# A change to a kernel

A Trainium2 kernel in raw Bass. Each change is traced through the code before it is run; then its result is given, and at the end why.

## The inputs

From the reference program:

~~~python
kernel_name = 'mk_hybrid_d2_jaxref_r4_c755e7'
~~~

The reference program's inputs, by name, type and shape:

~~~text
L0_attn_a_x: float32 [4, 1024, 256]
L0_attn_a_ln_g: float32 [256]
L0_attn_a_ln_b: float32 [256]
L0_attn_a_W_in: float32 [256, 1024]
L0_attn_a_conv_w: float32 [512, 1, 4]
L0_attn_a_conv_b: float32 [512]
L0_attn_a_W_xproj: float32 [512, 48]
L0_attn_a_W_dt: float32 [16, 512]
L0_attn_a_b_dt: float32 [512]
L0_attn_a_A_log: float32 [512, 16]
L0_attn_a_D: float32 [512]
L0_attn_a_W_out: float32 [512, 256]
L0_attn_b_w: float32 [256]
L0_attn_b_u: float32 [256]
L0_attn_b_rk: float32 [256]
L0_attn_b_rv: float32 [256]
L0_attn_b_rr: float32 [256]
L0_attn_b_crk: float32 [256]
L0_attn_b_crr: float32 [256]
L0_attn_b_Wk: float32 [256, 256]
L0_attn_b_Wv: float32 [256, 256]
L0_attn_b_Wr: float32 [256, 256]
L0_attn_b_Wck: float32 [1024, 256]
L0_attn_b_Wcv: float32 [256, 1024]
L0_attn_b_Wcr: float32 [256, 256]
L0_attn_b_ln1_g: float32 [256]
L0_attn_b_ln1_b: float32 [256]
L0_attn_b_ln2_g: float32 [256]
L0_attn_b_ln2_b: float32 [256]
L0_ffn_W_router: float32 [8, 256]
L0_ffn_b_router: float32 [8]
L0_ffn_experts_inter: float32 [8, 256, 1024]
L0_ffn_experts_out: float32 [8, 1024, 256]
L1_attn_a_A_log: float32 [256, 16]
L1_attn_a_D_param: float32 [256]
L1_attn_a_W_delta: float32 [256, 256]
L1_attn_a_b_delta: float32 [256]
L1_attn_a_W_B: float32 [256, 16]
L1_attn_a_W_C: float32 [256, 16]
L1_attn_a_W_router: float32 [256, 4]
L1_attn_a_Wg: float32 [4, 256, 512]
L1_attn_a_Wu: float32 [4, 256, 512]
L1_attn_a_Wd: float32 [4, 512, 256]
L1_attn_a_wn_exp: float32 [4, 512]
L1_attn_a_norm_w: float32 [256]
L1_attn_b_wq: float32 [256, 64]
L1_attn_b_bq: float32 [64]
L1_attn_b_wqc: float32 [64, 128]
L1_attn_b_bqc: float32 [128]
L1_attn_b_wqr: float32 [256, 128]
L1_attn_b_bqr: float32 [128]
L1_attn_b_wkv: float32 [256, 64]
L1_attn_b_bkv: float32 [64]
L1_attn_b_wkr: float32 [256, 128]
L1_attn_b_bkr: float32 [128]
L1_attn_b_wkc: float32 [64, 128]
L1_attn_b_bkc: float32 [128]
L1_attn_b_wv: float32 [64, 256]
L1_attn_b_bv: float32 [256]
L1_attn_b_wo: float32 [256, 256]
L1_attn_b_bo: float32 [256]
L1_ffn_Wr: float32 [256, 16]
L1_ffn_Wg: float32 [16, 256, 128]
L1_ffn_Wu: float32 [16, 256, 128]
L1_ffn_Wd: float32 [16, 128, 256]
L1_ffn_Sg: float32 [256, 256]
L1_ffn_Su: float32 [256, 256]
L1_ffn_Sd: float32 [256, 256]
~~~

## The kernel

This version passes the check below. Parts that the changes do not touch are left out, as marked.

~~~python
import itertools
from contextlib import ExitStack
import numpy as np
import concourse.bass as bass
from concourse import mybir
F32, BF16, I32 = mybir.dt.float32, mybir.dt.bfloat16, mybir.dt.int32
ACT, ALU, AX = mybir.ActivationFunctionType, mybir.AluOpType, mybir.AxisListType
P = 128
NB, L, D = 4, 1024, 256
T_ALL = NB * L
NT = T_ALL // P
DT = D // P
CH = 512
NC = T_ALL // CH
TPC = CH // P
CPB = L // CH
LN_EPS = 1e-5
BAR_B_MAX, H_MAX = 10.0, 10000.0
class Engine:
    def __init__(self, eng, name, stack, nc):
        self.e, self.n, self.seen = eng, 0, {}
        self.sem = stack.enter_context(nc.semaphore("done_" + name))
    def did(self, inst):
        self.n += 1
        inst.then_inc(self.sem, 1)
        return (self.sem, self.n)
    def wait(self, *marks):
        for m in marks:
            if m is None:
                continue
            if type(m) is list:
                self.wait(*m)
                continue
            sem, value = m
            if self.seen.get(sem.name, 0) < value:
                self.e.wait_ge(sem, value)
                self.seen[sem.name] = value
    def own(self):
        return (self.sem, self.n)
class Core:
    def __init__(self, nc, stack):
        self.nc, self.stack = nc, stack
        self.V = Engine(nc.vector, "vector", stack, nc)
        self.S = Engine(nc.scalar, "scalar", stack, nc)
        self.G = Engine(nc.gpsimd, "gpsimd", stack, nc)
        self.T = Engine(nc.tensor, "tensor", stack, nc)
        self.Q = Engine(nc.sync, "sync", stack, nc)
        self.streams, self.stage = {}, 0
        self.chunk_marks = [None] * NC
        self.owed, self.pending = False, None
    def dma(self, queue, out, in_, stream):
        return self.count(queue.e.dma_start(out, in_), stream)
    def count(self, inst, stream):
        if stream not in self.streams:
            self.streams[stream] = [self.stack.enter_context(self.nc.semaphore("dma_" + stream)), 0]
        s = self.streams[stream]
        s[1] += 16
        inst.then_inc(s[0], 16)
        return (s[0], s[1])
    def x_ready(self, c):
        if self.pending is not None:
            self.chunk_marks[c] = self.pending.through(TPC * (c + 1))
        return self.chunk_marks[c]
    def prefetch(self, n=1):
        if self.pending is not None:
            self.pending.prefetch(n)
    def x_is_ready(self):
        self.chunk_marks, self.pending = [self.V.own()] * NC, None
    def start_combine(self, M, ring=TPC):
        if self.owed:
            self.pending, self.owed = Combine(self, M, self.X, ring), False
    def barrier(self):
        marks = [e.own() for e in (self.V, self.S, self.G, self.T) if e.n]
        marks += [(s[0], s[1]) for s in self.streams.values()]
        for e in (self.V, self.S, self.G, self.T, self.Q):
            e.wait(*marks)
class Memory:
    def __init__(self, K):
        self.K, self.stack = K, ExitStack()
        K.stage += 1
        self.tag = f"s{K.stage}_"
    def sb(self, name, shape, dt=F32):
        return self.stack.enter_context(self.K.nc.sbuf_tensor(self.tag + name, shape, dt))
    def ps(self, name, shape, dt=F32):
        return self.stack.enter_context(self.K.nc.psum_tensor(self.tag + name, shape, dt))
    def free(self):
        self.K.barrier()
        self.stack.close()
def mid(ap, n):
    p, c = ap.shape
    return ap.unsqueeze(1).to_broadcast([p, n, c])
def last(ap, n):
    p, a = ap.shape
    return ap.unsqueeze(2).to_broadcast([p, a, n])
def layernorm_stats(K, M, src, n, wait, eps=LN_EPS):
    V, G = K.V, K.G
    st, mv, ve, rs = M.ln
    V.wait(wait)
    for i in range(n):
        V.did(V.e.bn_stats(st[:, i, :], src[:, i, :]))
    V.wait(V.own())
    for i in range(n):
        V.did(V.e.bn_aggr(mv[:, i, :], st[:, i, :]))
    V.wait(V.own())
    G.wait(V.did(V.e.tensor_scalar(ve[:, 0:n], mv[:, 0:n, 1], eps, None, ALU.add)))
    return G.did(G.e.tensor_tensor(rs[:, 0:n], ve[:, 0:n], K.neghalf[:, 0:n], ALU.pow))
def layernorm_apply(K, M, src, dst, n, stats):
    V = K.V
    st, mv, ve, rs = M.ln
    V.wait(stats)
    for i in range(n):
        V.did(V.e.tensor_scalar(dst[:, i, :], src[:, i, :], mv[:, i, 0:1], rs[:, i:i + 1],
                                ALU.subtract, ALU.mult))
    return V.own()
def layernorm_tiles(K, M, src, dst, n, wait):
    return layernorm_apply(K, M, src, dst, n, layernorm_stats(K, M, src, n, wait))
class Statistics:
    def __init__(self, M, i):
        self.ln = (M.sb(f"ln_stats{i}", [P, TPC, 6]), M.sb(f"ln_meanvar{i}", [P, TPC, 2]),
                   M.sb(f"ln_vareps{i}", [P, TPC]), M.sb(f"ln_rstd{i}", [P, TPC]))
def ln_buffers(M, n):
    M.ln = (M.sb("ln_stats", [P, n, 6]), M.sb("ln_meanvar", [P, n, 2]),
            M.sb("ln_vareps", [P, n]), M.sb("ln_rstd", [P, n]))
class Bank:
    def __init__(self, ap):
        self.ap, self.free = ap, None
def rotation(banks):
    turns = itertools.cycle(banks)
    return lambda: next(turns)
class Scan:
    AHEAD, RING = 2, 3
    def __init__(self, K, M, nd, ns):
        self.K, self.M, self.nd, self.ns = K, M, nd, ns
        self.dA = [M.sb(f"dA{i}", [P, nd, CH]) for i in range(self.RING)]
        self.dBu = [M.sb(f"dBu{i}", [P, nd, CH]) for i in range(self.RING)]
        self.Bb = [M.sb(f"Bb{i}", [P, CH]) for i in range(self.RING)]
        self.carry = M.sb("carry", [P, ns, nd])
        self.Bps = M.ps("B_rows", [P, CH])
        self.Cps = M.ps("C_rows", [P, CH])
        self.y = [M.ps(f"y_sum{i}", [P, CH]) for i in range(nd)]
        self.b_copied = self.y_free = None
        self.dbu_done, self.decayed, self.scanned, self.c_made, self.weighed, self.summed, self.b_marks = {}, {}, {}, {}, {}, {}, {}
    def rows_b(self, g, BC3, sel, ready):
        n, r, S, T = g % self.ns, g % self.RING, self.K.S, self.K.T
        T.wait(ready, self.b_copied)
        b_made = T.did(T.e.matmul(self.Bps[:], sel[:, n, :], BC3, start=True, stop=True))
        before = g - self.RING
        S.wait(b_made, self.dbu_done.get(before), self.scanned.get(before))
        self.b_copied = self.b_marks[g] = S.did(S.e.activation(self.Bb[r][:], self.Bps[:], ACT.Copy))
    def inputs(self, g, dt, dtu, A, ready):
        nd, n, r, S, G = self.nd, g % self.ns, g % self.RING, self.K.S, self.K.G
        before = g - self.RING
        S.wait(ready, self.scanned.get(before))
        for d in range(nd):
            S.did(S.e.activation(self.dA[r][:, d, :], dt[:, d, :], ACT.Exp, scale=A[:, d, n:n + 1]))
        self.decayed[g] = S.own()
        G.wait(ready, self.b_marks[g], self.summed.get(before))
        self.dbu_done[g] = G.did(G.e.tensor_tensor(self.dBu[r][:], dtu, mid(self.Bb[r][:], nd), ALU.mult))
    def rows_c(self, g, BC3, sel, ready):
        T, n = self.K.T, g % self.ns
        T.wait(ready, self.weighed.get(g - 1))
        self.c_made[g] = T.did(T.e.matmul(self.Cps[:], sel[:, 16 + n, :], BC3, start=True, stop=True))
    def scan(self, g, general=None):
        nd, V = self.nd, self.K.V
        c, n, r = g // self.ns, g % self.ns, g % self.RING
        V.wait(self.decayed[g], self.dbu_done[g])
        for d in range(nd):
            V.did(V.e.tensor_tensor_scan(
                self.dBu[r][:, d, :], self.dA[r][:, d, :], self.dBu[r][:, d, :],
                0.0 if c % CPB == 0 else self.carry[:, n, d:d + 1], ALU.mult, ALU.add))
        if general is not None:
            general(self, r, n, c)
        self.scanned[g] = V.own()
    def weigh(self, g):
        nd, V, n, r = self.nd, self.K.V, g % self.ns, g % self.RING
        V.wait(self.scanned[g])
        V.did(V.e.tensor_copy(self.carry[:, n, :], self.dBu[r][:, :, CH - 1]))
        V.wait(self.c_made[g], V.own())
        self.weighed[g] = V.did(V.e.tensor_tensor(
            self.dBu[r][:], self.dBu[r][:], mid(self.Cps[:], nd), ALU.mult))
    def total(self, g):
        T, n, r = self.K.T, g % self.ns, g % self.RING
        T.wait(self.weighed[g])
        if n == 0:
            T.wait(self.y_free)
        for d in range(self.nd):
            T.did(T.e.matmul(self.y[d][:], self.K.ident[:], self.dBu[r][:, d, :],
                             start=n == 0, stop=n == self.ns - 1))
        self.summed[g] = T.own()
def run_scan(sc, front, take_y, back, operands, general=None):
    n_side = sum(1 for _ in front(0))
    last_side = sc.ns - 1 - sc.AHEAD
    n_total = NC * sc.ns
    def rows_b(g):
        dt, dtu, BC3, A, sel, ready = operands(g // sc.ns)
        sc.rows_b(g, BC3, sel, ready)
    def rows_c(g):
        dt, dtu, BC3, A, sel, ready = operands(g // sc.ns)
        sc.rows_c(g, BC3, sel, ready)
    def inputs(g):
        dt, dtu, BC3, A, sel, ready = operands(g // sc.ns)
        sc.inputs(g, dt, dtu, A, ready)
# ... lines 203 to 205 left out
    rows_c(0)
    for c in range(NC):
        side = itertools.chain(back(c - 1) if c else (), front(c + 1) if c + 1 < NC else ())
        pairs = -(-(n_side + 6) // 2)
        for n in range(sc.ns):
# ... lines 211 to 234 left out
            if ahead:
                inputs(g + sc.AHEAD)
    take_y(NC - 1)
    for _ in back(NC - 1):
        pass
def split3(K, src, dst, rest, ready):
    V = K.V
    V.wait(ready)
    V.wait(V.did(V.e.tensor_copy(dst[0:96, :], src[0:96, :])))
    V.did(V.e.tensor_tensor(rest[32:64, :], src[32:64, :], dst[32:64, :], ALU.subtract))
    V.wait(V.did(V.e.tensor_tensor(rest[64:96, :], src[64:96, :], dst[64:96, :], ALU.subtract)))
    V.did(V.e.tensor_copy(dst[32:64, :], rest[32:64, :]))
    V.wait(V.did(V.e.tensor_copy(dst[64:96, :], rest[64:96, :])))
    V.wait(V.did(V.e.tensor_tensor(rest[64:96, :], rest[64:96, :], dst[64:96, :], ALU.subtract)))
    return V.did(V.e.tensor_copy(dst[64:96, :], rest[64:96, :]))
def mamba_stage(K, W):
    V, S, G, T, Q = K.V, K.S, K.G, K.T, K.Q
    X = K.X
    DI, NS, R = 512, 16, 16
    ND = DI // P
    M = Memory(K)
# ... lines 256 to 263 left out
    A = M.sb("A", [P, ND, NS])
# ... lines 265 to 300 left out
    def front(c):
# ... lines 302 to 310 left out
        K.x_written[c] = added = V.did(V.e.tensor_tensor(x4, x4, xn[:], ALU.add))
        yield
        yield
        h_ready = layernorm_apply(K, M, xn, xn, TPC, [stats, added])
        yield
        for k in range(DT):
            f = pick()
            T.wait(h_ready, f.free)
            for i in range(TPC):
                T.did(T.e.transpose(f.ap[:, i * P:(i + 1) * P], xn[:, i, k * P:(k + 1) * P], K.ident[:]))
            made = T.own()
            yield
            S.wait(made, st["hT_free"])
            f.free = hT_ready = S.did(S.e.activation(hT[:, k, :], f.ap[:], ACT.Identity,
                                                     bias=lnv[:, k, 1:2], scale=lnv[:, k, 0:1]))
            yield
        V.wait(st["hist"])
        if c % CPB:
            hist = V.did(V.e.tensor_copy(uraw[:, :, 0:3], uraw[:, :, CH:CH + 3]))
        else:
            hist = V.did(V.e.memset(uraw[:, :, 0:3], 0.0))
        for step in range(2 * ND):
            d, is_z = step // 2, step % 2
            e = d + ND * is_z
            f = pick()
            T.wait(hT_ready, f.free)
            for k in range(DT):
                T.did(T.e.matmul(f.ap[:], w_in[:, k, e * P:(e + 1) * P], hT[:, k, :],
                                 start=k == 0, stop=k == DT - 1))
            made = T.own()
            yield
            S.wait(made, hist, st["chunk_done"][r])
            f.free = S.did(S.e.activation(zs[r][:, d, :] if is_z else uraw[:, d, 3:3 + CH], f.ap[:], ACT.Copy))
            if not is_z:
                S.wait(f.free, st["u_free"])
                tapped = S.did(S.e.activation(cv[:, d, :], uraw[:, d, 0:CH], ACT.Identity,
                                              bias=vec[:, d, 4:5], scale=vec[:, d, 0:1]))
                yield
                continue
            V.wait(tapped)
            for t in range(1, 4):
                V.wait(V.did(V.e.scalar_tensor_tensor(cv[:, d, :], uraw[:, d, t:t + CH], vec[:, d, t:t + 1],
                                                      cv[:, d, :], ALU.mult, ALU.add)))
            yield
        st["hT_free"] = T.own()
        st["hist"] = V.own()
        S.wait(st["hist"], S.own())
        S.did(S.e.activation(u[r][:], cv[:], ACT.Silu))
        S.did(S.e.activation(zs[r][:], zs[r][:], ACT.Silu))
        st["u_free"] = S.own()
        yield
        yield
        f = pick()
        T.wait(st["u_free"], f.free)
        for k in range(ND):
            T.did(T.e.matmul(f.ap[0:96, :], w_bc[:, k, :, :].rearrange("p a b -> p (a b)"), u[r][:, k, :],
                             start=k == 0, stop=k == ND - 1))
        made = T.own()
        yield
        split_done = f.free = split3(K, f.ap, BC3[r], rest, [made, st["chunk_done"][r]])
        yield
        f = pick()
        T.wait(f.free)
        for k in range(ND):
            T.did(T.e.matmul(f.ap[0:R, :], w_dtr[:, k, :], u[r][:, k, :], start=k == 0, stop=k == ND - 1))
        made = T.own()
        yield
        S.wait(made)
        f.free = rank_ready = S.did(S.e.activation(dtr[:], f.ap[0:R, :], ACT.Copy))
        yield
        ab = cv
        for d in range(ND):
            f = pick()
            T.wait(f.free, rank_ready)
            T.did(T.e.matmul(f.ap[:], w_dt[:, d * P:(d + 1) * P], dtr[:], start=True, stop=True))
            made = T.own()
            yield
            S.wait(made, st["u_free"])
            absolute = S.did(S.e.activation(ab[:, d, :], f.ap[:], ACT.Abs, bias=vec[:, d, 5:6]))
            V.wait(absolute)
            relu = V.did(V.e.tensor_scalar(dt[r][:, d, :], f.ap[:], vec[:, d, 5:6], 0.0, ALU.add, ALU.max))
            f.free = [absolute, relu]
            yield
        S.wait(S.own())
        S.wait(S.did(S.e.activation(ab[:], ab[:], ACT.Exp, scale=-1.0)))
        S.did(S.e.activation(ab[:], ab[:], ACT.Ln, bias=1.0))
        yield
        yield
        V.wait(S.own(), V.own())
        made = V.did(V.e.tensor_tensor(dt[r][:], dt[r][:], ab[:], ALU.add))
        st["u_free"] = made
        G.wait(made)
        st["ready"][r] = [G.did(G.e.tensor_tensor(dtu[r][:], dt[r][:], u[r][:], ALU.mult)), made, split_done]
        yield
    def take_y(c):
        r = c % 2
        V.wait(sc.summed[(c + 1) * NS - 1])
        for d in range(ND):
            V.did(V.e.scalar_tensor_tensor(u[r][:, d, :], u[r][:, d, :], vec[:, d, 6:7], sc.y[d][:],
                                           ALU.mult, ALU.add))
        sc.y_free = V.own()
    def back(c):
# ... lines 413 to 430 left out
        st["chunk_done"][r] = [T.own(), V.own()]
    K.x_written = [None] * NC
    run_scan(sc, front, take_y, back, lambda c: (dt[c % 2], dtu[c % 2][:], BC3[c % 2][:], A, sel, st["ready"][c % 2]))
    K.x_is_ready()
    M.free()
SLOT_TILES = 80
SLOTS = SLOT_TILES * P
ZERO_ROW = SLOTS
DROPPED = 1 << 20
def channel_major(K, xn, xT, bank, ready, free):
    S, T = K.S, K.T
    marks = []
    for k in range(DT):
        f = bank()
        T.wait(ready, f.free)
        for i in range(TPC):
            T.did(T.e.transpose(f.ap[:, i * P:(i + 1) * P], xn[:, i, k * P:(k + 1) * P], K.ident[:]))
        S.wait(T.own(), free)
        f.free = S.did(S.e.activation(xT[:, k, :], f.ap[:], ACT.Copy))
        marks.append(f.free)
    return marks
class Routing:
    def __init__(self, K, M, E, capacity=None):
        self.K, self.M, self.E, self.cap = K, M, E, capacity
# ... lines 455 to 468 left out
        self.rev = M.sb("reversed_iota", [P, E])
        self.ones = M.sb("route_ones", [P, E])
        if capacity is None:
            self.ej = M.sb("tile_compare", [P, SLOT_TILES, E])
            self.ef = M.sb("tile_expert_f", [P, SLOT_TILES])
            self.tile_expert = M.sb("tile_expert", [P, SLOT_TILES], I32)
    def run(self, made, bias=None, normalise=False):
        K, E = self.K, self.E
        V, S, T = K.V, K.S, K.T
        p, a, b, red, fl = self.p, self.a, self.b, self.red, self.fl
        ranks = ExitStack()
        self.within = ranks.enter_context(K.nc.psum_tensor(self.M.tag + "rank_within_tile", [P, NT, E], F32))
        self.totals = ranks.enter_context(K.nc.psum_tensor(self.M.tag + "tile_totals", [P, NT, E], F32))
        def v(inst):
            V.wait(V.did(inst))
# ... lines 484 to 522 left out
        if self.cap is None:
            v(V.e.tensor_scalar(self.keep[:], mid(K.iota[:, 0:NT], E), float(P), None, ALU.mult))
            v(V.e.tensor_tensor(count[:], last(self.cum[:, :, NT - 1], NT), self.keep[:], ALU.is_gt))
            v(V.e.tensor_reduce(self.nt[:], count[:], AX.X, ALU.add))
            v(V.e.memset(self.ones[:], 1.0))
            v(V.e.tensor_tensor_scan(self.end[:], self.ones[:], self.nt[:], 0.0, ALU.mult, ALU.add))
            v(V.e.tensor_tensor(self.ej[:], last(K.iota[:, 0:SLOT_TILES], E), mid(self.end[:], SLOT_TILES), ALU.is_ge))
            v(V.e.tensor_reduce(self.ef[:], self.ej[:], AX.X, ALU.add))
# ... lines 531 to 567 left out
    def scatter(self, rows, routed):
        K, G = self.K, self.K.G
        G.wait(routed, K.sorted_read)
        for t in range(NT):
            for i in range(2):
                done = K.count(G.e.indirect_dma_start(
                    K.sorted_in, bass.IndirectOffsetOnAxis(ap=self.scatter_to[i][:, t:t + 1], axis=0),
                    rows[:, t, :], None, bounds_check=SLOTS - 1, oob_is_err=False), "scatter")
        return done
class Combine:
    def __init__(self, K, M, into, ring=4):
        self.K, self.into, self.ring, self.at = K, into, ring, 0
        self.got = [[M.sb(f"gathered{i}_{j}", [P, D]) for j in range(2)] for i in range(ring)]
        self.used, self.arrived, self.gathered = [None] * ring, {}, 0
        self.prefetch(ring)
    def prefetch(self, n):
        for t in range(self.gathered, min(self.gathered + n, self.at + self.ring, NT)):
            self.gather(t)
    def gather(self, t):
        G, s = self.K.G, t % self.ring
        self.gathered = t + 1
        G.wait(self.used[s])
        for i in range(2):
            self.arrived[t] = self.K.count(G.e.indirect_dma_start(
                self.got[s][i][:], None, self.K.sorted_out,
                bass.IndirectOffsetOnAxis(ap=self.K.pick_row[i][:, t:t + 1], axis=0),
                bounds_check=SLOTS, oob_is_err=False), f"gather{s}")
    def through(self, end, ready=None):
        V, step = self.K.V, min(self.ring, TPC)
# ... lines 597 to 611 left out
def moe0_stage(K, W):
    V, S, G, T, Q = K.V, K.S, K.G, K.T, K.Q
    E, I = 8, 1024
    CAP = -(-T_ALL * 5 // (4 * E))
    CT = CAP // P
    KI = I // P
    M = Memory(K)
    lns = [Statistics(M, i) for i in range(2)]
    R = Routing(K, M, E, CAP)
# ... lines 621 to 631 left out
    def load_expert(e):
        r = e % 2
        Q.wait(freed[r])
        K.dma(Q, w_in[r][:], W["L0_ffn_experts_inter"][e].rearrange("(k p) i -> p k i", p=P), f"expert{r}")
        return K.dma(Q, w_out[r][:], W["L0_ffn_experts_out"][e].rearrange("(k p) i -> p k i", p=P), f"expert{r}")
# ... lines 637 to 640 left out
    stats = layernorm_stats(K, lns[0], K.X[:, 0:TPC, :], TPC, K.x_ready(0))
    for c in range(NC):
        r = c % 2
        tiles = slice(TPC * c, TPC * (c + 1))
        if c + 1 < NC:
            ahead = layernorm_stats(K, lns[1 - r], K.X[:, TPC * (c + 1):TPC * (c + 2), :], TPC, K.x_ready(c + 1))
        normed = layernorm_apply(K, lns[r], K.X[:, tiles, :], xn[:, tiles, :], TPC, stats)
# ... lines 648 to 661 left out
    HALF = CAP // 2
# ... lines 663 to 665 left out
    def load_rows(e):
        r = e % 2
        Q.wait(rows_free[r])
        rows_here[r] = K.dma(Q, rows[r][:], K.sorted_in[e * CAP:(e + 1) * CAP, :].rearrange("(t p) c -> p t c", p=P), f"rows{r}")
# ... lines 670 to 728 left out
    K.sorted_read = [rows_here[0], rows_here[1]]
    K.owed = True
    M.free()
def do(E, issue, *marks):
    E.wait(*marks)
    return E.did(issue())
def run_lanes(chunk, n, skew, lanes=2):
    active, started, since = [], 0, skew
    while active or started < n:
        if started < n and len(active) < lanes and since >= skew:
            active.append(chunk(started))
            started += 1
            since = 0
        since += 1
        for g in list(active):
            if next(g, "end") == "end":
                active.remove(g)
class Lane:
    def __init__(self, ln, xn, hh, xa, mx, pp, aa, m0, k, v, sr, kw, ea, eb, rr, d1, scr):
        self.ln, self.done = ln, None
        self.xn, self.hh, self.xa, self.mx, self.pp, self.aa, self.m0 = xn, hh, xa, mx, pp, aa, m0
        self.k, self.v, self.sr, self.kw, self.ea, self.eb, self.rr = k, v, sr, kw, ea, eb, rr
        self.d1, self.scr = d1, scr
def rwkv_stage(K, W):
    V, S, G, T, Q = K.V, K.S, K.G, K.T, K.Q
    X = K.X
    HID = 4 * D
    KH = HID // P
    NEG = -1e38
    M = Memory(K)
# ... lines 759 to 770 left out
    MIX = {"k": 2, "v": 3, "r": 4, "ck": 5, "cr": 6}
# ... lines 772 to 777 left out
    def lane(i):
        shapes = {n: [P, TPC, D] for n in ("xn", "hh")}
        shapes.update({n: [P, DT, 1 + CH] for n in ("xa", "mx", "pp", "aa")})
        shapes.update({n: [P, DT, CH] for n in ("m0", "k", "v", "sr", "kw", "ea", "eb", "rr", "d1")})
        shapes["scr"] = [P, 2, D]
        ln = tuple(M.sb(f"l{i}_{n}", sh) for n, sh in (("st", [P, TPC, 6]), ("mv", [P, TPC, 2]),
                                                       ("ve", [P, TPC]), ("rs", [P, TPC])))
        return Lane(ln, **{n: M.sb(f"l{i}_{n}", sh) for n, sh in shapes.items()})
# ... lines 786 to 790 left out
    def to_channels(src, dst, gain, bias, ready, free):
        marks = []
        for k in range(DT):
            f = for_transposes()
            T.wait(ready, f.free)
            for i in range(TPC):
                T.did(T.e.transpose(f.ap[:, i * P:(i + 1) * P], src[:, i, k * P:(k + 1) * P], K.ident[:]))
            f.free = do(S, lambda: S.e.activation(dst[:, k, 1:], f.ap[:], ACT.Identity,
                                                  bias=vec[:, k, bias:bias + 1], scale=vec[:, k, gain:gain + 1]),
                        T.own(), free)
            marks.append(f.free)
        return marks
    def mix_before(xa, dst, kind, ready, free):
        m = MIX[kind]
        for k in range(DT):
            mark = do(S, lambda: S.e.activation(dst[:, k, :], xa[:, k, 0:CH], ACT.Copy, scale=omr[:, k, m:m + 1]),
                      ready, free)
        return mark
    def mix_now(xa, dst, kind, ready):
        m = MIX[kind]
        for k in range(DT):
            mark = do(V, lambda: V.e.scalar_tensor_tensor(
                dst[:, k, :], xa[:, k, 1:], vec[:, k, m:m + 1], dst[:, k, :], ALU.mult, ALU.add), ready)
        return mark
    prev = {}
    carry = {n: [M.sb(f"carry_{n}{i}", [P, DT, 1]) for i in range(2)] for n in ("xa", "mx", "rr", "pp", "aa", "xb")}
    def start_column(name, buf, c, value, free=None):
        if c % CPB == 0:
            return do(V, lambda: V.e.memset(buf[:, :, 0:1], value), free)
        return do(V, lambda: V.e.tensor_copy(buf[:, :, 0:1], carry[name][(c - 1) % 2][:]), prev[name], free)
    def save_column(name, ap, c, ready):
        prev[name] = do(V, lambda: V.e.tensor_copy(carry[name][c % 2][:], ap), ready)
    def chunk(c):
        b = lanes[c % 2]
        x4 = X[:, TPC * c:TPC * (c + 1), :]
# ... lines 826 to 842 left out
        for kind, to in (("k", b.m0), ("v", b.ea), ("r", b.eb)):
# ... lines 844 to 846 left out
        for kind, to in (("k", b.m0), ("v", b.ea), ("r", b.eb)):
# ... lines 848 to 866 left out
        for f, d, to, of, mark in made:
# ... lines 868 to 944 left out
        save_column("xb", b.mx[:, :, CH:], c, list(xb_ready))
        xb_ready.append(col)
        begun_k = mix_before(b.mx, b.m0, "ck", xb_ready, read)
        begun_r = mix_before(b.mx, b.k, "cr", xb_ready, d1)
        yield
        mk = mix_now(b.mx, b.m0, "ck", [begun_k] + xb_ready)
        mr = mix_now(b.mx, b.k, "cr", [begun_r] + xb_ready)
        yield
        made, relu, sq = {}, {}, {}
        for h in range(KH + 2):
            if h >= 2:
                sq[h - 2] = do(V, lambda: V.e.tensor_tensor(kc[:, h - 2, :], kc[:, h - 2, :], kc[:, h - 2, :], ALU.mult),
                               relu[h - 2])
            if 1 <= h <= KH:
                f, mark = made[h - 1]
                relu[h - 1] = f.free = do(S, lambda: S.e.activation(kc[:, h - 1, :], f.ap[:], ACT.Relu), mark, kc_free[0])
            if h < KH:
                f = for_products()
                T.wait(mk, f.free)
                for k in range(DT):
                    T.did(T.e.matmul(f.ap[:], w_ck[:, k, h * P:(h + 1) * P], b.m0[:, k, :],
                                     start=k == 0, stop=k == DT - 1))
                made[h] = (f, T.own())
            yield
        scr_free, gate = [None, None], {}
        for i in range(TPC + 2):
            if i >= 2:
                f, scr = made[i - 2][0], b.scr[:, i % 2, :]
                prod = f.free = do(V, lambda: V.e.tensor_tensor(scr, scr, f.ap[:, D:2 * D], ALU.mult), gate[i - 2])
                scr_free[i % 2] = do(V, lambda: V.e.tensor_tensor(x4[:, i - 2, :], x4[:, i - 2, :], scr, ALU.add), prod, grown)
            if 1 <= i <= TPC:
                f, mark = made[i - 1]
                gate[i - 1] = do(S, lambda: S.e.activation(b.scr[:, (i - 1) % 2, :], f.ap[:, 0:D], ACT.Sigmoid),
                                 mark, scr_free[(i - 1) % 2])
            if i < TPC:
                f = for_output()
                T.wait(mr, sq[KH - 1], f.free)
                for k in range(DT):
                    T.did(T.e.matmul(f.ap[:, 0:D], b.k[:, k, i * P:(i + 1) * P], w["cr"][:, k, :],
                                     start=k == 0, stop=k == DT - 1))
                for h in range(KH):
                    T.did(T.e.matmul(f.ap[:, D:2 * D], kc[:, h, i * P:(i + 1) * P], w_cv[:, h, :],
                                     start=h == 0, stop=h == KH - 1))
                made[i] = (f, T.own())
                kc_free[0] = T.own()
            yield
        b.done = [V.own(), S.own(), G.own(), T.own()]
    SKEW = 20
    run_lanes(chunk, NC, SKEW)
    K.x_is_ready()
    M.free()
def expert_tiles(K, M, R, E, F, w_gu, w_d, routed, scattered, rms=False):
    V, S, G, T, Q = K.V, K.S, K.G, K.T, K.Q
    FK = F // P
    n_tiles = 2 * NT + E
    wide = 2 * F > CH
    RING = 4
    rows = [M.sb(f"rows{i}", [P, D]) for i in range(RING)]
    xT = [M.sb(f"rowsT{i}", [P, DT, P]) for i in range(2)]
    act = [M.sb(f"act{i}", [P, F]) for i in range(2)]
    mid_ = [M.sb(f"mid{i}", [P, F]) for i in range(2)]
    midT = [M.sb(f"midT{i}", [P, FK, P]) for i in range(2)]
    out = [M.sb(f"result{i}", [P, D]) for i in range(RING)]
    sq = M.sb("squares", [P, F])
    ss = [M.sb(f"sum_squares{i}", [P, 1]) for i in range(4)]
    rs = [M.sb(f"inverse_rms{i}", [P, 1]) for i in range(4)]
    if wide:
        tb = [Bank(M.ps("transposed", [P, CH]))]
        gb = [Bank(M.ps(f"gate_up{i}", [P, 2 * CH])) for i in range(2)]
        hb = [Bank(M.ps("mid_transposed", [P, CH]))]
        ob = [Bank(M.ps("result_sum", [P, CH]))]
    else:
        tb, gb, hb, ob = ([Bank(M.ps(f"{n}{i}", [P, CH])) for i in range(n_b)]
                          for n, n_b in (("transposed", 1), ("gate_up", 2), ("mid_transposed", 1), ("result_sum", 1)))
    gu_flat = w_gu[:].rearrange("p e k f -> p (e k f)")
    d_flat = w_d[:].rearrange("p e k c -> p (e k c)")
    rows_here, rows_free = {}, [None] * RING
    xT_ready, xT_free, mid_ready, mid_free, midT_ready, midT_free = {}, [None] * 2, {}, [None] * 2, {}, [None] * 2
    rs_ready, stored, expert = {}, [None] * RING, {}
    Q.wait(scattered)
    T.wait(routed)
    def load(j):
        Q.wait(rows_free[j % RING])
        rows_here[j] = K.dma(Q, rows[j % RING][:], K.sorted_in[j * P:(j + 1) * P, :], f"rows{j % RING}")
    def transpose(j):
        b = tb[j % len(tb)]
        T.wait(rows_here[j], b.free)
        for k in range(DT):
            T.did(T.e.transpose(b.ap[:, k * P:(k + 1) * P], rows[j % RING][:, k * P:(k + 1) * P], K.ident[:]))
        rows_free[j % RING] = T.own()
        b.free = xT_ready[j] = do(S, lambda: S.e.activation(
            xT[j % 2][:], b.ap[:, 0:DT * P].rearrange("p (k q) -> p k q", k=DT), ACT.Copy), T.own(), xT_free[j % 2])
    def up(j):
        b = gb[j % len(gb)]
        expert[j] = T.e.value_load(R.tile_expert[0:1, j:j + 1], min_val=0, max_val=E - 1)
        T.wait(xT_ready[j], b.free)
# ... lines 1041 to 1058 left out
    def turn(j):
        b = hb[j % len(hb)]
        T.wait(mid_ready[j], b.free)
        for k in range(FK):
            T.did(T.e.transpose(b.ap[:, k * P:(k + 1) * P], mid_[j % 2][:, k * P:(k + 1) * P], K.ident[:]))
        mid_free[j % 2] = T.own()
        b.free = midT_ready[j] = do(V, lambda: V.e.tensor_copy(
            midT[j % 2][:], b.ap[:, 0:F].rearrange("p (k q) -> p k q", k=FK)), T.own(), midT_free[j % 2])
# ... lines 1067 to 1095 left out
    K.sorted_read = [rows_here[j] for j in range(n_tiles - RING, n_tiles)]
    return stored
def ssm1_stage(K, W):
    V, S, G, T, Q = K.V, K.S, K.G, K.T, K.Q
    X, E, F, NS = K.X, 4, 512, 16
    M = Memory(K)
    R = Routing(K, M, E)
# ... lines 1103 to 1110 left out
    A = M.sb("A", [P, DT, NS])
# ... lines 1112 to 1206 left out
        def v(inst):
            V.wait(V.did(inst))
# ... lines 1209 to 1251 left out
    def take_y(c):
        r = c % 2
        V.wait(sc.summed[(c + 1) * NS - 1], st["y_read"][r])
        for d in range(DT):
            V.did(V.e.scalar_tensor_tensor(y[r][:, d, :], xT[r][:, d, :], vec[:, d, 1:2], sc.y[d][:],
                                           ALU.mult, ALU.add))
        sc.y_free = st["done"][r] = V.own()
# ... lines 1259 to 1283 left out
    M = M0
# ... lines 1285 to 1298 left out
    G.wait(expert_tiles(K, M, R, E, F, w_gu, w_d, routed, scattered, rms=True))
    V.wait(scattered)
    own = Combine(K, M, y_rows)
    sums, rt = M.sb("y_sums", [P, NT]), M.sb("y_rms", [P, NT])
    sq = M.sb("y_squares", [P, D])
    def normalise(tiles, ready):
        V.wait(ready)
        for t in range(tiles.start, tiles.stop):
            do(V, lambda: V.e.scalar_tensor_tensor(X[:, t, :], y_rows[:, t, :], rt[:, t:t + 1], X[:, t, :],
                                                   ALU.mult, ALU.add))
    behind = None
    for c in range(NC):
        tiles = slice(TPC * c, TPC * (c + 1))
        S.wait(own.through(tiles.stop))
# ... lines 1313 to 1324 left out
def moe1_stage(K, W):
    V, S, G, T, Q = K.V, K.S, K.G, K.T, K.Q
    X, E, F, FS = K.X, 16, 128, 256
    M = Memory(K)
    R = Routing(K, M, E)
# ... lines 1330 to 1345 left out
    MS = Memory(K)
    xT = [MS.sb(f"xT{i}", [P, DT, CH]) for i in range(NC)]
    hs = [MS.sb(f"shared_act{i}", [P, FS // P, CH]) for i in range(2)]
    hm = [MS.sb(f"shared_mid{i}", [P, FS // P, CH]) for i in range(2)]
# ... lines 1350 to 1352 left out
    stats = layernorm_stats(K, lns[0], X[:, 0:TPC, :], TPC, K.x_ready(0))
    for c in range(NC):
        r = c % 2
        tiles = slice(TPC * c, TPC * (c + 1))
        if c + 1 < NC:
            ahead = layernorm_stats(K, lns[1 - r], X[:, TPC * (c + 1):TPC * (c + 2), :], TPC, K.x_ready(c + 1))
        normed = layernorm_apply(K, lns[r], X[:, tiles, :], xn[:, tiles, :], TPC, stats)
# ... lines 1360 to 1367 left out
    act_free, mid_free = [None, None], [None, None]
    for c in range(NC):
        r = c % 2
        for f in range(FS // P):
# ... lines 1372 to 1398 left out
    K.owed = True
    M.free()
def attention_stage(K, W):
    V, S, G, T, Q = K.V, K.S, K.G, K.T, K.Q
    X = K.X
    HD, HU, DC = 16, 8, 64
    KT = L // P
    Q_PARTS, K_PARTS = (0, 0, 1, 0, 2, 1), (0, 1, 0, 2, 0, 1)
    ROWS = 6 * HD
    M = Memory(K)
    ln_buffers(M, TPC)
    w = {}
    for n, rows, c in (("wq", D, DC), ("wkv", D, DC), ("wqr", D, P), ("wqr_turned", D, P), ("wkr", D, P),
                       ("wkr_turned", D, P), ("wo", D, D)):
        w[n] = M.sb("w_" + n, [P, DT, c])
        K.dma(Q, w[n][:], W["attn_" + n].rearrange("(k p) c -> p k c", p=P), "weights")
    for n, c in (("wqc", P), ("wkc", P), ("wv", D)):
        w[n] = M.sb("w_" + n, [DC, c])
        K.dma(Q, w[n][:], W["attn_" + n], "weights")
    b64 = M.sb("latent_biases", [DC, 2])
    b128 = M.sb("biases", [P, 6])
    bv, bo = M.sb("bv", [P, D]), M.sb("bo", [P, D])
    cos, sin = M.sb("cos", [P, L]), M.sb("sin", [P, L])
    ident_bf = M.sb("ident_bf", [P, P], BF16)
    mask_qk, mask_kq = M.sb("mask_qk", [P, P], BF16), M.sb("mask_kq", [P, P], BF16)
    for to, n in ((b64, "attn_b64"), (b128, "attn_b128"), (bv, "attn_bv"), (bo, "attn_bo"), (cos, "const_cos"),
                  (sin, "const_sin"), (ident_bf, "const_ident_bf"), (mask_qk, "const_mask_qk"),
                  (mask_kq, "const_mask_kq")):
        loaded = K.dma(Q, to[:], W[n], "weights")
    for e in (V, S, G, T):
        e.wait(loaded)
    xT = M.sb("xT", [P, DT, L])
    latent = {"q": M.sb("latent_q", [DC, L]), "k": M.sb("latent_k", [DC, L])}
    pre = M.sb("pre_gelu", [P, L])
    full = M.sb("activated", [P, L])
    xn = full[:].rearrange("p (a c) -> p a c", a=TPC)
    parts = {n: M.sb("parts_" + n, [P, 3, L], BF16) for n in "qk"}
    QS = [M.sb(f"queries{i}", [ROWS + 3, HU, L], BF16) for i in range(2)]
    KS = [M.sb(f"keys{i}", [ROWS + 3, HU, L], BF16) for i in range(2)]
    V1 = [M.sb(f"values{i}", [P, KT, HU, 32]) for i in range(2)]
    mx = M.sb("maxima", [P, KT, HU, 2])
    mn = M.sb("minus_max", [P, KT * HU])
    mT = M.sb("max_rows", [KT * HU, P])
    mP = M.sb("max_parts", [KT * HU, 3, P], BF16)
    PT = [M.sb(f"weights_T{i}", [P, 4, CH]) for i in range(2)]
    oT = M.sb("out_T", [P, CH])
    rec = M.sb("reciprocal", [P, 4, 4])
    O = M.sb("out_rows", [P, KT, D])
    oTT, oTT_free = [M.sb(f"out_channels{i}", [P, DT, P]) for i in range(2)], [None, None]
    dram = {n: K.nc.dram_tensor(f"parts_of_{n}", [3, P, L], BF16, kind="Internal").ap() for n in "qk"}
    dram_m = K.nc.dram_tensor("parts_of_max", [3, HU, KT, P], BF16, kind="Internal").ap()
    st_ = [M.ps(f"scores_T{i}", [P, 2, CH]) for i in range(2)]
    sb2 = [Bank(M.ps(f"scores{i}", [P, CH])) for i in range(2)]
    ob, mb = Bank(M.ps("out_sum", [P, CH])), Bank(M.ps("misc", [P, CH]))
    for i in range(2):
        V.did(V.e.memset(V1[i][:], 0.0))
        V.did(V.e.memset(KS[i][ROWS:ROWS + 3, :, :], 1.0))
    V.wait(V.own())
    for i in range(2):
        V.did(V.e.memset(V1[i][:, :, :, HD], 1.0))
    V.did(V.e.memset(mx[:], -1e38))
    V.wait(V.own())
    for e in (S, T, Q):
        e.wait(V.own())
    unit_done = [None, None]
    ready = {}
    st = {"staged": {"q": None, "k": None}, "mx": None, "m_stored": None, "part_free": None}
    def unit_a(u):
        b, ct, r = u // DT, u % DT, u % 2
        spare = [mb] + sb2
        turns = itertools.cycle(spare)
        if ct == 0:
            for c2 in range(CPB):
                c = b * CPB + c2
                stats = layernorm_stats(K, M, X[:, TPC * c:TPC * (c + 1), :], TPC, K.x_ready(c))
                yield
                V.wait(st.get("full_free"))
                normed = layernorm_apply(K, M, X[:, TPC * c:TPC * (c + 1), :], xn, TPC, stats)
                yield
                for k in range(DT):
                    f = next(turns)
                    T.wait(normed, f.free)
                    for i in range(TPC):
                        T.did(T.e.transpose(f.ap[:, i * P:(i + 1) * P], xn[:, i, k * P:(k + 1) * P], K.ident[:]))
                    st["full_free"] = T.own()
                    f.free = x_here = do(S, lambda: S.e.activation(xT[:, k, c2 * CH:(c2 + 1) * CH], f.ap[:], ACT.Copy),
                                         T.own(), st["part_free"])
                K.prefetch(2)
                yield
            for j, (n, wn) in enumerate((("q", "wq"), ("k", "wkv"))):
                for c2 in range(CPB):
                    f = next(turns)
                    T.wait(x_here, f.free)
                    for k in range(DT):
                        T.did(T.e.matmul(f.ap[0:DC, :], w[wn][:, k, :], xT[:, k, c2 * CH:(c2 + 1) * CH],
                                         start=k == 0, stop=k == DT - 1))
                    K.prefetch()
                    f.free = latent_here = do(S, lambda: S.e.activation(
                        latent[n][:, c2 * CH:(c2 + 1) * CH], f.ap[0:DC, :], ACT.Gelu, bias=b64[:, j:j + 1]),
                        T.own(), st["part_free"])
                yield
            T.wait(latent_here)
        for j, n in enumerate("qk"):
            if ct == 0:
                for c2 in range(CPB):
                    cs, f = slice(c2 * CH, (c2 + 1) * CH), next(turns)
                    T.wait(f.free)
                    T.did(T.e.matmul(f.ap[:], w["wqc" if n == "q" else "wkc"][:], latent[n][:, cs], start=True, stop=True))
                    f.free = made = do(S, lambda: S.e.activation(full[:, cs], f.ap[:], ACT.Gelu, bias=b128[:, j:j + 1]),
                                       T.own(), st.get("full_free"))
                yield
# ... lines 1510 to 1535 left out
            st["staged"][n] = K.dma(Q, dram[n].rearrange("a c t -> c a t"), pt[:], "stage_" + n)
            to, order = (QS[r], Q_PARTS) if n == "q" else (KS[r], K_PARTS)
            Q.wait(st["staged"][n], unit_done[r])
            for i, part in enumerate(order):
# ... lines 1540 to 1556 left out
        for _ in range(3):
# ... lines 1558 to 1561 left out
        for h in range(HU):
            for qt in range(KT):
                for half in range(qt // 4 + 1):
# ... lines 1565 to 1568 left out
                    T.wait(f.free)
                    T.did(T.e.matmul(f.ap[:, 0:n_keys], QS[r][0:ROWS, h, qt * P:(qt + 1) * P],
                                     KS[r][0:ROWS, h, half * CH:half * CH + n_keys], start=True, stop=not diagonal))
                    if diagonal:
                        T.did(T.e.matmul(f.ap[:, n_keys - P:n_keys], ident_bf[:], mask_qk[:], start=False, stop=True))
# ... lines 1574 to 1590 left out
        Q.wait(st["m_stored"])
        st["m_stacked"] = K.dma(Q, QS[r][ROWS:ROWS + 3, :, :], dram_m.rearrange("a h q t -> a h (q t)"), f"stack_m{r}")
        ready[u] = [v_ready, st["m_stacked"], st["stacked_q"], st["stacked_k"]]
        yield
    score_free, pt_free, pt_n = [None, None], [None, None], [0]
    o_read = [None]
    def unit_b(u):
# ... lines 1598 to 1601 left out
        def product(hg, qh, kt, pt, slot, weighed):
            last_kt = 4 * qh + 3
            o = max(0, kt * P - qh * CH)
            T.wait(weighed, ob.free if kt == 0 else None)
            for j in range(4):
                T.did(T.e.matmul(ob.ap[32 * j:32 * j + 32, o:CH], V1[r][:, kt, hg * 4 + j, :],
                                 pt[:, j, o:CH], start=kt == 0, stop=kt == last_kt))
            pt_free[slot] = T.own()
            if kt == last_kt:
                ob.free = taken = do(S, lambda: S.e.activation(oT[:], ob.ap[:], ACT.Copy), T.own(), st.get("oT_free"))
                later.append(lambda: finish(hg, qh, taken))
# ... lines 1613 to 1626 left out
        for hg, qh, kt in steps:
# ... lines 1628 to 1632 left out
            for pair in range(2):
                T.wait(score_free[pair])
                for j in range(2):
                    h = hg * 4 + pair * 2 + j
                    T.did(T.e.matmul(st_[pair][:, j, o:CH], KS[r][:, h, kt * P:(kt + 1) * P],
                                     QS[r][:, h, qh * CH + o:(qh + 1) * CH], start=True, stop=not diagonal))
                    if diagonal:
# ... lines 1640 to 1680 left out
    K.start_combine(M, ring=2)
# ... lines 1682 to 1684 left out
    for _ in unit_a(0):
# ... lines 1686 to 1690 left out
        for _ in unit_b(u):
# ... lines 1692 to 1696 left out
        for _ in side:
# ... lines 1698 to 1700 left out
STAGES = {"mamba": mamba_stage, "moe0a": moe0_stage, "moe0b": moe0_stage,
          "rwkv": rwkv_stage, "ssm1": ssm1_stage, "moe1a": moe1_stage, "moe1b": moe1_stage,
          "attn": attention_stage}
ORDER = ["mamba", "moe0a", "rwkv", "moe0b", "ssm1", "moe1a", "attn", "moe1b"]
def zero_rows(K, ready):
    K.Q.wait(ready, K.zeros_made)
    for s0 in range(0, SLOT_TILES, 8):
        for to in (K.sorted_in, K.sorted_out):
            K.dma(K.Q, to[s0 * P:(s0 + 8) * P, :].rearrange("(p a) (b c) -> p (a b) c", p=P, b=2),
                  mid(K.zeros[:], 16), "zeros")
    K.sorted_read = K.dma(K.Q, K.sorted_out[SLOTS:SLOTS + 1, :].rearrange("a (b c) -> (a b) c", b=2),
                          K.zeros[0:2, :], "zeros")
def build_program(nc, W, x_in, out, stages):
    with ExitStack() as stack:
        K = Core(nc, stack)
        K.X = stack.enter_context(nc.sbuf_tensor("residual", [P, NT, D], F32))
        K.ident = stack.enter_context(nc.sbuf_tensor("identity", [P, P], F32))
        K.neghalf = stack.enter_context(nc.sbuf_tensor("neghalf", [P, NT], F32))
# ... lines 1719 to 1721 left out
        x_tiles, out_tiles = (ap.rearrange("(t p) c -> p t c", p=P) for ap in (x_in, out))
        for c in range(NC):
            tiles = slice(TPC * c, TPC * (c + 1))
            queue, stream = (K.Q, "x") if c == 0 else (K.S, f"x{c}")
            K.chunk_marks[c] = K.dma(queue, K.X[:, tiles, :], x_tiles[:, tiles, :], stream)
        K.iota, K.before, K.ones_bf = (stack.enter_context(nc.sbuf_tensor(n, [P, P], t)) for n, t in
                                       (("iota", F32), ("before", BF16), ("ones_bf", BF16)))
        K.dma(K.Q, K.iota[:], W["const_iota"], "const")
        K.dma(K.Q, K.before[:], W["const_before"], "const")
        consts = K.dma(K.Q, K.ones_bf[:], W["const_ones"], "const")
        K.sorted_in = nc.dram_tensor("sorted_rows", [SLOTS, D], F32, kind="Internal").ap()
        K.sorted_out = nc.dram_tensor("sorted_results", [SLOTS + 1, D], F32, kind="Internal").ap()
        K.pick_weight, K.pick_row = ([stack.enter_context(nc.sbuf_tensor(f"{n}{i}", [P, NT], t)) for i in range(2)]
                                     for n, t in (("pick_weight", F32), ("pick_row", I32)))
        K.zeros = stack.enter_context(nc.sbuf_tensor("zeros", [P, D // 2], F32))
        K.zeros_made = K.V.did(K.V.e.memset(K.zeros[:], 0.0))
        if stages[0] != "mamba":
            zero_rows(K, None)
        for e in (K.V, K.S, K.G, K.T):
            e.wait(consts, half)
        for s in stages:
            STAGES[s](K, W)
        M = Memory(K)
        K.start_combine(M, ring=2 * TPC)
        for c in range(NC):
            tiles = slice(TPC * c, TPC * (c + 1))
            K.Q.wait(K.x_ready(c))
            K.prefetch(TPC)
            K.dma(K.Q, out_tiles[:, tiles, :], K.X[:, tiles, :], "out")
        M.free()
def prepare(inputs):
    bf16 = mybir.dt.np(BF16)
    a = {k: np.asarray(v) for k, v in inputs.items()}
    x = np.ascontiguousarray(a.pop("L0_attn_a_x").reshape(T_ALL, D))
    def cols(v):
        return v.reshape(-1, P).T
    W = {k: np.ascontiguousarray(a["L0_attn_a_" + k[10:]]) for k in
         ("L0_attn_a_W_in", "L0_attn_a_W_out", "L0_attn_a_W_dt", "L0_attn_a_W_xproj", "L0_attn_a_A_log")}
    conv = a["L0_attn_a_conv_w"][:, 0, :]
    W["mamba_vectors"] = np.ascontiguousarray(np.stack(
        [cols(conv[:, t]) for t in range(4)]
        + [cols(a["L0_attn_a_" + n]) for n in ("conv_b", "b_dt", "D", "D")], axis=-1))
    W["mamba_ln"] = np.ascontiguousarray(np.stack([cols(a["L0_attn_a_ln_g"]), cols(a["L0_attn_a_ln_b"])], axis=-1))
    W["const_identity"] = np.eye(P, dtype=np.float32)
    sel = np.zeros((96, 32, P), np.float32)
    for j in range(32):
        sel[[j, 32 + j, 64 + j], j, :] = 1
    W["const_selectors"] = sel.astype(bf16)
    iota = np.arange(P, dtype=np.float32)
    W["const_iota"] = np.tile(iota, (P, 1))
    W["const_before"] = (iota[:, None] < iota[None, :]).astype(bf16)
    W["const_ones"] = np.ones((P, P), bf16)
    W["L0_router_T"] = np.ascontiguousarray(a["L0_ffn_W_router"].T)
    W["L0_router_bias"] = np.ascontiguousarray(np.broadcast_to(a["L0_ffn_b_router"], (P, 8)))
    for k in ("k", "v", "r", "cr", "ck", "cv"):
        W[f"rwkv_W{k}_T"] = np.ascontiguousarray(a["L0_attn_b_W" + k].T)
    W["rwkv_vectors"] = np.ascontiguousarray(np.stack([cols(a["L0_attn_b_" + n]) for n in (
        "w", "u", "rk", "rv", "rr", "crk", "crr", "ln1_g", "ln1_b", "ln2_g", "ln2_b", "w")], axis=-1))
    W["ssm_vectors"] = np.ascontiguousarray(np.stack([cols(a["L1_attn_a_b_delta"]), cols(a["L1_attn_a_D_param"])], axis=-1))
    W["L1_norm_w"] = np.ascontiguousarray(np.broadcast_to(a["L1_attn_a_norm_w"], (P, D)))
    W["L1_inner_gain"] = np.ascontiguousarray(a["L1_attn_a_wn_exp"].reshape(4, 4, P).transpose(2, 0, 1))
    for k in ("W_delta", "W_router", "W_B", "W_C", "A_log", "Wg", "Wu", "Wd"):
        W["L1_attn_a_" + k] = a["L1_attn_a_" + k]
    for k in ("Wr", "Wg", "Wu", "Wd", "Sg", "Su", "Sd"):
        W["L1_ffn_" + k] = a["L1_ffn_" + k]
    at = {k[10:]: v for k, v in a.items() if k.startswith("L1_attn_b_")}
    for k in ("wq", "wkv", "wqr", "wkr", "wqc", "wkc", "wv", "wo"):
        W["attn_" + k] = at[k]
    turn = lambda v: np.concatenate([v[..., P // 2:], v[..., :P // 2]], axis=-1)
    W["attn_wqr_turned"], W["attn_wkr_turned"] = (np.ascontiguousarray(turn(at[k])) for k in ("wqr", "wkr"))
    W["attn_b64"] = np.ascontiguousarray(np.stack([at["bq"], at["bkv"]], axis=-1))
    W["attn_b128"] = np.ascontiguousarray(np.stack(
        [at["bqc"], at["bkc"], at["bqr"], turn(at["bqr"]), at["bkr"], turn(at["bkr"])], axis=-1))
    for k in ("bv", "bo"):
        W["attn_" + k] = np.ascontiguousarray(np.broadcast_to(at[k], (P, D)))
    inv_freq = (1.0 / np.float32(10000.0) ** (np.arange(0, P, 2, dtype=np.float32) / np.float32(P))).astype(np.float32)
    freqs = np.arange(L, dtype=np.float32)[:, None] * inv_freq[None, :]
    W["const_cos"] = np.ascontiguousarray(np.cos(np.concatenate([freqs, freqs], -1)).T.astype(np.float32))
    W["const_sin"] = np.ascontiguousarray(np.sin(np.concatenate([-freqs, freqs], -1)).T.astype(np.float32))
    W["const_ident_bf"] = np.eye(P).astype(bf16)
    above = iota[:, None] < iota[None, :]
    W["const_mask_qk"] = np.where(above, -1e30, 0).astype(bf16)
    W["const_mask_kq"] = np.where(above.T, -1e30, 0).astype(bf16)
    for k in ("L0_ffn_experts_inter", "L0_ffn_experts_out"):
        W[k] = a[k]
    return x, W
def kernel(**inputs):
    import concourse.bacc as _bacc
    from concourse.bass_utils import run_bass_kernel_spmd as _run
    nc = _bacc.Bacc("TRN2", target_bir_lowering=False, num_devices=1)
    x, W = prepare(inputs)
    arrays = {"in_x": x, **{"in_" + k: np.ascontiguousarray(v) for k, v in W.items()}}
    aps = {k: nc.dram_tensor(k, v.shape, mybir.dt.from_np(v.dtype), kind="ExternalInput").ap()
           for k, v in arrays.items()}
    out = nc.dram_tensor("out_x", (T_ALL, D), F32, kind="ExternalOutput").ap()
    build_program(nc, {k: aps["in_" + k] for k in W}, aps["in_x"], out, ORDER)
    r = _run(nc, [arrays], core_ids=[0])
    return r.results[0]["out_x"].reshape(NB, L, D)
~~~

## The check

Each version is built for the chip and then run in the instruction-level simulator with its race detector on. The run must end, and the outputs must be finite and agree with the reference within bounds. A version can fail by a data race, a semaphore race, a deadlock, NaN or inf, wrong values, a read of memory that it has not written, or a refusal by the build. The simulator fills memory that was never written with NaN and refuses most reads of bytes that still belong to an earlier tile.

## Change 1, to the kernel above

~~~diff
--- before.py
+++ after.py
@@ -358,8 +358,8 @@
         S.did(S.e.activation(u[r][:], cv[:], ACT.Silu))
         S.did(S.e.activation(zs[r][:], zs[r][:], ACT.Silu))
         st["u_free"] = S.own()
-        yield
-        yield
+        for _ in range(4):
+            yield
         f = pick()
         T.wait(st["u_free"], f.free)
         for k in range(ND):
@@ -989,8 +989,7 @@
                 kc_free[0] = T.own()
             yield
         b.done = [V.own(), S.own(), G.own(), T.own()]
-    SKEW = 20
-    run_lanes(chunk, NC, SKEW)
+    run_lanes(chunk, NC, skew=17)
     K.x_is_ready()
     M.free()
 def expert_tiles(K, M, R, E, F, w_gu, w_d, routed, scattered, rms=False):
@@ -1452,14 +1451,14 @@
     ob, mb = Bank(M.ps("out_sum", [P, CH])), Bank(M.ps("misc", [P, CH]))
     for i in range(2):
         V.did(V.e.memset(V1[i][:], 0.0))
-        V.did(V.e.memset(KS[i][ROWS:ROWS + 3, :, :], 1.0))
+        ones_here = K.dma(Q, KS[i][ROWS:ROWS + 3, :, :], W["const_ones_rows"], "weights")
     V.wait(V.own())
     for i in range(2):
         V.did(V.e.memset(V1[i][:, :, :, HD], 1.0))
     V.did(V.e.memset(mx[:], -1e38))
     V.wait(V.own())
     for e in (S, T, Q):
-        e.wait(V.own())
+        e.wait(V.own(), ones_here)
     unit_done = [None, None]
     ready = {}
     st = {"staged": {"q": None, "k": None}, "mx": None, "m_stored": None, "part_free": None}
@@ -1770,6 +1769,7 @@
     iota = np.arange(P, dtype=np.float32)
     W["const_iota"] = np.tile(iota, (P, 1))
     W["const_before"] = (iota[:, None] < iota[None, :]).astype(bf16)
+    W["const_ones_rows"] = np.ones((3, 8, L), bf16)
     W["const_ones"] = np.ones((P, P), bf16)
     W["L0_router_T"] = np.ascontiguousarray(a["L0_ffn_W_router"].T)
     W["L0_router_bias"] = np.ascontiguousarray(np.broadcast_to(a["L0_ffn_b_router"], (P, 8)))
~~~

### Trace

1. The hunks in order.
 - Mamba `front`: two `yield` lines become four. No buffer, bank or semaphore is named, but `n_side` and `pairs` grow.
 - Rwkv: `SKEW = 20` becomes `skew=17`. This moves the relative issue order of two lanes that share `kc`, the `for_products` and `for_output` banks, and `carry`/`prev`.
 - Attention: the V memset of `KS[i][ROWS:ROWS + 3, :, :]` becomes a Q DMA, twice, on stream "weights". `ones_here` joins the waits of S, T and Q.
 - `prepare`: adds `const_ones_rows`, shape (3, 8, 1024), bf16.

2. Extra yields. Can a wait now name something not yet issued? A mark is returned by `did` or `count` after the instruction is emitted, so the moved instructions still wait on earlier ones. `n_side = sum(1 for _ in front(0))` counts the two new yields, and `pairs = -(-(n_side + 6) // 2)` grows by one. How `pairs` is spent per step lies in lines 211 to 234, left out. In the printed part, `T.wait(st["u_free"], f.free)` still guards the next bank and `u[r]`. Nothing printed breaks.

3. Skew 17, shared `kc`. Call the first step of the `h` loop k0. The first Relu write of `kc` is issued at k0+1. The loop has KH+2 = 10 steps, so output step i=3, the last reader, is at k0+13, where `kc_free[0] = T.own()` is set. The next lane, at least 17 steps behind, writes `kc` at k0+18 or later, with `kc_free[0]` in its Relu wait. 18 > 13, so `kc` holds.

4. Skew 17, banks and carries. In the `h` loop a bank picked at step h is read at h+1. Whether the other lane's picks in that interval can wrap the rotation depends on the bank count (lines 786 to 790) and on phases in lines 826 to 944, which are left out. `prev["xb"]` must be saved by chunk c-1 before odd chunk c starts its column; the start line is also unseen. This place stays open and carries no verdict.

5. The new DMA operands. The destination `KS[i][96:99, :, :]` is [3, 8, 1024] bf16 and the source has the same shape and dtype, so no cast is needed on Q. `prepare` returns the array in W, and `kernel` declares an input for every W entry, so the name exists. The previous owner of the bytes was closed by `Memory.free`, whose `barrier` makes Q wait too.

6. Who reads the ones? The printed reader is T, through `KS[r][:, h, ...]`. `e.wait(V.own(), ones_here)` covers T with the latest stream total, which includes both new DMAs. V and G do not wait on it, and no printed V or G line reads rows 96 to 98. The data itself is ordered.

7. What does sharing "weights" do to the older wait? Let B be the stream count at entry. The weight loads are 7 + 3 + 9 = 19 DMAs, each adding 16, so `loaded` is B+304. V, S, G and T each run `e.wait(loaded)`, a wait for B+304. Q is absent from that loop: `for e in (V, S, G, T)`.

8. Q's stream is then 19 loads followed directly by the two new DMAs, raising the total to B+320 and B+336. Is there a Q wait between them? The printed lines from the last weight load to `ones_here` contain no Q wait; the first Q wait, `e.wait(V.own(), ones_here)`, comes after both. So the new increments can be posted while earlier loads are still in flight.

9. Can they fill the older wait? The Trainium skill states that an HWDGE DMA using k engines has the sequencer post 16-k increments at once, and that completion is not FIFO per issuing engine. The slowest dim here is 3, so k = 3 and 13 increments are posted immediately per DMA, 26 for the pair. B+304 can then be reached with up to 26 increments of the 19 loads missing, or 32 when the new DMAs finish early. Two DMAs in flight on one semaphore with a wait at an intermediate count is the case the skill warns of.

10. Before the change B+304 was the whole outstanding total, so no other increment could meet it. Now it is an intermediate value. A consequence is that T or S could read a `w[n]` or `cos` not yet landed.

11. Ranking. The semaphore fault needs no special values and follows from the printed order on Q. The lane banks are only an unseen possibility, and the yields change no wait. The forecast is a semaphore race on the "weights" semaphore at the attention stage's `e.wait(loaded)`, with a read of unlanded weights as its downstream effect.

Verdict before the run: it fails with a semaphore race (chance of passing: 8 in 100).

### Result

The version failed with a semaphore race.

~~~text
SemaphoreRace: Activation (I-35134) waits for semaphore $114 dma_weights >= 1120, which can be met by SP (I-35101) (incremented it to 832), SP (I-35102) (incremented it to 848), SP (I-35103) (incremented it to 864), SP (I-35104) (incremented it to 880), SP (I-35105) (incremented it to 896), SP (I-35106) (incremented it to 912), SP (I-35107) (incremented it to 928), SP (I-35108) (incremented it to 944), SP (I-35109) (incremented it to 960), SP (I-35110) (incremented it to 976), SP (I-35111) (incremented it to 992), SP (I-35112) (incremented it to 1008), SP (I-35113) (incremented it to 1024), SP (I-35114) (incremented it to 1040), SP (I-35115) (incremented it to 1056), SP (I-35116) (incremented it to 1072), SP (I-35117) (incremented it to 1088), SP (I-35118) (incremented it to 1104), SP (I-35119) (incremented it to 1120) and also by SP (I-35103) (incremented it to 864), SP (I-35104) (incre
~~~

## Trying a fix

Steps 7 to 10 found this fault: Activation's `dma_weights >= 1120` is B+304 with B = 816, and SP's 832 to 1120 are the 19 loads. The alternative set is cut off. Q must wait for `loaded` before issuing the ones; that needs no extra semaphore.

~~~diff
--- before.py
+++ after.py
@@ -1425,5 +1425,5 @@
                   (mask_kq, "const_mask_kq")):
         loaded = K.dma(Q, to[:], W[n], "weights")
-    for e in (V, S, G, T):
+    for e in (V, S, G, T, Q):
         e.wait(loaded)
     xT = M.sb("xT", [P, DT, L])
~~~

Q now issues both ones loads only after all 19 counted loads have landed, so their increments cannot fill the older wait. S, T and Q still wait for the final total. Q waits only for its own earlier DMAs, so no cycle arises, and no space or semaphore is added. The remaining risk is a fault hidden in the lane rotation under skew 17, whose bank counts are left out; a pass is likely. Chance of passing: 87 in 100.

The patched version passed the check.

The run confirms that no fault shows once Q waits for `loaded` before it issues the two ones DMAs; the patched version was not run on a chip. The patch cures the fault: the older wait can no longer be met by the new increments. It gives up the overlap of those DMAs with the 19 loads. A stream name of their own in the `ones_here` line would keep that overlap, at one more semaphore.

## Why change 1 failed

The deciding rule is in the message and in the Trainium skill: DMAs in flight on one semaphore can fill each other's count. An increment that a wait did not count is safe when it is ordered after the wait, or after the increments that the wait counted; here it was ordered after neither.

Before the change the last load made the final total, and `barrier` in `M.free()` had settled earlier increments. The skill says a stale read was observed on trn2 for such sharing; here harm on a chip is not shown.

The trace in hindsight. Steps 7 to 10 decided it: an older wait becomes an intermediate count once Q issues two more DMAs on that semaphore. One consequence is false: step 10 says that T or S could read a weight that has not landed, and step 11 repeats such a read as the downstream effect. Between `e.wait(loaded)` and `e.wait(V.own(), ones_here)` neither T nor S issues an instruction, and the second wait asks for B + 336, which needs all 19 loads and both new DMAs to have landed.

Step 4 stopped at left-out lines, as did step 2 over the use of `pairs`. The patched version keeps the skew of 17 and the four yields, so the simulator finds no fault in either; a chip run of them was not made. V and G lack that second wait; V's reads of the loaded tensors lie in left-out lines, and the message shows no early read.

To carry over. When a DMA is added to a stream whose earlier total some engine still waits for, check whether the new DMA is ordered after that wait, or after the increments that the wait counts, as it is when the issuing queue first waits for the same total. If it is ordered after neither, the new increments can meet the old wait.
